# A change to a kernel

A Trainium2 kernel in raw Bass. Each change is traced through the code before it is run; then its result is given, and at the end why.

## The inputs

The reference program's inputs, by name, type and shape:

~~~text
x: float32 [8, 512, 512]
condB_theta: float32 [8]
condB_phi: float32 [8]
itok_B_34_63: int32 [8]
fside_Bx16xSxS_0: float32 [8, 16, 512, 512]
itok_B_0_15: int32 [8]
condB_dt: float32 [8]
mask_Bx1xSxS_bk0: bool [8, 1, 512, 512]
L1_cond_W_ada: float32 [512, 1024]
L1_cond_b_ada: float32 [1024]
L1_cond_Wq: float32 [512, 512]
L1_cond_bq: float32 [512]
L1_cond_Wk: float32 [512, 512]
L1_cond_bk: float32 [512]
L1_cond_Wv: float32 [512, 512]
L1_cond_bv: float32 [512]
L1_cond_Wo: float32 [512, 512]
L1_cond_bo: float32 [512]
L1_cond_W1: float32 [512, 2048]
L1_cond_b1: float32 [2048]
L1_cond_W2: float32 [2048, 512]
L1_cond_b2: float32 [512]
L1_cond_g2: float32 [512]
L1_cond_beta2: float32 [512]
L2_cond_down_W: float32 [128, 512]
L2_cond_down_b: float32 [128]
L2_cond_up_W: float32 [512, 128]
L2_cond_up_b: float32 [512]
L2_cond_expert_W: float32 [16, 128, 128]
L2_cond_expert_b: float32 [16, 128]
L2_cond_domain_emb: float32 [16, 128]
L2_cond_ln_gamma: float32 [512]
L2_cond_ln_beta: float32 [512]
L3_cond_A_grid: float32 [2, 512, 512]
L3_cond_B_grid: float32 [3, 512, 512]
~~~

## The kernel

This version passes the check below. Parts that the changes do not touch are left out, as marked.

~~~python
import math
from contextlib import ExitStack
import concourse.bass as bass
import concourse.mybir as mybir
from concourse.alu_op_type import AluOpType as ALU
ACT = mybir.ActivationFunctionType
F32 = mybir.dt.float32
F32R = mybir.dt.float32r
BF16 = mybir.dt.bfloat16
I32 = mybir.dt.int32
U8 = mybir.dt.uint8
P = 128
S = 512
D = 512
T = S // P
DT = D // P
HEADS = 16
DH = D // HEADS
GH = P // DH
GROUPS = HEADS // GH
STEPS = GROUPS * T
UNITS = STEPS * GH
# ... lines 23 to 30 left out
START = 1
# ... lines 32 to 36 left out
def apart(engine, passed):
    engine.sem_inc(passed, 1)
def identity(nc, pool, ident, zeroed):
    nc.gpsimd.memset(ident[:, :], 0.0).then_inc(zeroed, 1)
# ... lines 41 to 43 left out
def setup(nc, a, cond_dram, bias_dram):
    B = a["x"].shape[0]
    with ExitStack() as ctx:
        def sb(name, shape, dt=F32):
            return ctx.enter_context(nc.sbuf_tensor("su_" + name, shape, dt))
        def sem(name):
            return ctx.enter_context(nc.semaphore("su_" + name))
        ident = sb("ident", [P, P])
# ... lines 52 to 66 left out
        ps_t = ctx.enter_context(nc.psum_tensor("su_ps_t", [P, 512], F32))
        ps_c = ctx.enter_context(nc.psum_tensor("su_ps_c", [P, 2, 512], F32))
        ps_b = ctx.enter_context(nc.psum_tensor("su_ps_b", [P, 512], F32))
        small_in, wada_in, wo_in = sem("small_in"), sem("wada_in"), sem("wo_in")
        zeroed, ident_made, chain, waved = sem("zeroed"), sem("ident_made"), sem("chain"), sem("waved")
        turned, turned_out, cond_mm, bias_mm = sem("turned"), sem("turned_out"), sem("cond_mm"), sem("bias_mm")
        rows_done, stored = sem("rows_done"), sem("stored")
        SMALL = 7
        with nc.Block() as block:
# ... lines 76 to 92 left out
            def _(pool):
                identity(nc, pool, ident, zeroed).then_inc(ident_made, 1)
            @block.vector
            def _(dve):
# ... lines 97 to 109 left out
                then(v.tensor_scalar(turns[:, :, :], turns[:, :, :], ROUND, None, ALU.add))
                then(v.tensor_scalar(turns[:, :, :], turns[:, :, :], ROUND, None, ALU.subtract))
                for part in (TWO_PI_A, TWO_PI_B, TWO_PI_C):
                    then(v.scalar_tensor_tensor(angle[:, :, :], turns[:, :, :], -part, angle[:, :, :], ALU.mult, ALU.add))
                then(v.tensor_scalar(angle[:, 1, :], angle[:, 1, :], math.pi / 2, None, ALU.add))
# ... lines 115 to 118 left out
                v.tensor_tensor(cond[:, 0:2 * D].rearrange("b (c n) -> b c n", c=2), ps_c[0:B, :, :],
                                b_ada[:, :].rearrange("b (c n) -> b c n", c=2), ALU.add).then_inc(chain, 1)
                dve.wait_ge(chain, done[0] + 1)
                v.tensor_scalar(cond[:, 0:D], cond[:, 0:D], 1.0, None, ALU.add).then_inc(chain, 1)
# ... lines 123 to 125 left out
                v.tensor_tensor(bias[:, :], ps_b[:, :], bo[:, :], ALU.add).then_inc(rows_done, 1)
# ... lines 127 to 135 left out
            def _(pe):
                pe.wait_ge(ident_made, 1)
                pe.wait_ge(waved, 2)
                for t in range(DT):
                    last = nc.tensor.transpose(ps_t[:, t * B:(t + 1) * B], silu[:, t * P:(t + 1) * P], ident[0:B, 0:B])
                last.then_inc(turned, 1)
                pe.wait_ge(turned_out, 1)
                pe.wait_ge(wada_in, 16)
                for c in range(2):
                    for t in range(DT):
                        last = nc.tensor.matmul(ps_c[0:B, c, :], silu_t[:, t, :], w_ada[:, t, c * D:(c + 1) * D],
                                                start=(t == 0), stop=(t == DT - 1))
                last.then_inc(cond_mm, 1)
                pe.wait_ge(wo_in, 48)
                for t in range(DT):
                    last = nc.tensor.matmul(ps_b[:, :], bv[:, t:t + 1].to_broadcast([P, P]), wo[:, t, :],
                                            start=(t == 0), stop=(t == DT - 1))
                last.then_inc(bias_mm, 1)
def attention(nc, a, cond_dram, bias_dram, x1_dram):
    B = a["x"].shape[0]
    with ExitStack() as ctx:
        def sb(name, shape, dt=F32):
            return ctx.enter_context(nc.sbuf_tensor("at_" + name, shape, dt))
        def sem(name):
            return ctx.enter_context(nc.semaphore("at_" + name))
        def bank(name):
            return ctx.enter_context(nc.psum_tensor("at_" + name, [P, 512], F32))
        ident = sb("ident", [P, P])
        split = [[sb(f"{n}_{part}", [P, DT, D], F32R) for part in ("hi", "lo")] for n in ("wq", "wk", "wv")]
        wq, wk, wv = split
        wo = sb("wo", [P, DT, D])
        bq_raw, bq, bk = sb("bq_raw", [P, GROUPS]), sb("bq", [P, GROUPS]), sb("bk", [P, GROUPS])
        bo = sb("bo", [P, D])
# ... lines 169 to 175 stand in the diff
        xn = x_in
        residual = sb("residual", [P, T, D])
        mask_in = sb("mask_in", [P, T, S], U8)
        masked_add = sb("masked_add", [P, T, S], BF16)
        xt = [sb(f"xt_{part}", [P, DT, S], F32R) for part in ("hi", "lo")]
        v_sb = sb("v_sb", [P, T, D])
        q_parts = [sb(f"q_{part}", [P, S], F32R) for part in ("hi", "lo")]
        k_parts = [sb(f"k_{part}", [P, S], F32R) for part in ("hi", "lo")]
# ... lines 184 to 192 stand in the diff
        spoilt = [sb(f"spoilt{i}", [P, GH]) for i in range(2)]
        recip = [sb(f"recip{i}", [P, GH]) for i in range(2)]
        recip_b = [sb(f"recip_b{i}", [P, P]) for i in range(2)]
        ctx_t = sb("ctx_t", [P, GROUPS, S])
        ps_s = [bank(f"ps_s{i}") for i in range(2)]
        ps_p = [bank(f"ps_p{i}") for i in range(2)]
        ps_x = [bank(f"ps_x{i}") for i in range(2)]
# ... lines 200 to 206 stand in the diff
        rounded, weights_split = sem("rounded"), sem("weights_split")
        stacked = [sem(f"stacked{i}") for i in range(2)]
        job_filled = [sem(f"job_filled{i}") for i in range(2)]
        job_taken = [sem(f"job_taken{i}") for i in range(2)]
        scores_ready, scores_biased, probs_ready = sem("scores_ready"), sem("scores_biased"), sem("probs_ready")
        probs_turned = sem("probs_turned")
        turned_taken = [sem(f"turned_taken{i}") for i in range(2)]
        recip_made, recip_ready, recip_spread, recip_copied = sem("recip_made"), sem("recip_ready"), sem("recip_spread"), sem("recip_copied")
        spoil_chain = sem("spoil_chain")
        ctx_ready, ctx_taken, x1_made, x1_stored = sem("ctx_ready"), sem("ctx_taken"), sem("x1_made"), sem("x1_stored")
        JOB_V, JOB_X = 0, T + 2 * (GROUPS - 1)
        JOB_O = [JOB_X + DT + k for k in (1, 3, 4, 5)]
        JOB_Q0, JOB_K0 = JOB_X + DT, JOB_X + DT + 2
        JOBS = T + 2 * GROUPS + DT + T
        NJ = JOBS // 2
        BEFORE = JOB_X // 2
        BEHIND = (1, 3)
        PARTS = DT + 2 * GROUPS
        PART_X, PART_Q0 = 2 * (GROUPS - 1), 2 * (GROUPS - 1) + DT
# ... lines 226 to 232 stand in the diff
        def filled(b, n):
            return NJ * (b + 1) + n // 2 + 1
        def slot_q(g):
# ... lines 236 to 242 stand in the diff
            @block.sync
            def _(sp):
                for counted in job_taken:
                    sp.sem_inc(counted, BEFORE)
                for counted in [*job_taken, *turned_taken, *stacked, x1_stored, mod_chain, norm_chain]:
                    sp.sem_inc(counted, START)
                def next_inputs(n):
# ... lines 250 to 255 stand in the diff
                sp.dma_start(bq_raw[:, :], a["L1_cond_bq"].rearrange("(t p) -> p t", p=P), allow_slow_non_contiguous=True).then_inc(weights_in, 16)
                sp.dma_start(bk[:, :], a["L1_cond_bk"].rearrange("(t p) -> p t", p=P), allow_slow_non_contiguous=True).then_inc(weights_in, 16)
# ... lines 258 to 274 stand in the diff
                g_ = nc.gpsimd
                identity(nc, pool, ident, zeroed).then_inc(ident_made, 1)
# ... lines 277 to 283 stand in the diff
                    g_.tensor_tensor(rstd[:, :], rstd[:, :], power[:, :], ALU.pow).then_inc(rstd_made, 1)
                def modulate(n, t):
                    if t == 0:
                        pool.wait_ge(norm_chain, START + NORM * n + NORM)
                        pool.wait_ge(rstd_made, n + 1)
                    g_.tensor_tensor(xn[:, t, :], xn[:, t, :], cond[:, 0:D], ALU.mult).then_inc(mod_chain, 1)
                    pool.wait_ge(mod_chain, START + MOD * n + 2 + 2 * t)
                    g_.tensor_tensor(xn[:, t, :], xn[:, t, :], cond[:, D:2 * D],
                                     ALU.add).then_inc(xn_ready if t == T - 1 else mod_chain, 1)
# ... lines 293 to 300 stand in the diff
                        pool.wait_ge(x1_stored, START + 16 * b)
                    g_.tensor_tensor(residual[:, t, :], xn[:, t, :], bo[:, :], ALU.add).then_inc(residual_made, 1)
                pool.wait_ge(ident_made, 3)
                inverse_deviation(0)
                for t in range(T):
                    modulate(0, t)
                pool.wait_ge(weights_in, 16 * 7)
                pool.wait_ge(weights_split, 6)
                with pool.Fori(0, B) as b:
                    for u in range(UNITS):
# ... lines 311 to 320 stand in the diff
                    ins.then_inc(norm_chain, 1)
# ... lines 322 to 345 stand in the diff
                    yield
                ready()
                apart(dve, passed)
                for t in range(T):
                    link(v.bn_aggr(moments[:, t, :], stats[:, t, :]))
                for _ in range(8):
                    yield
                dve.wait_ge(rstd_made, n + 1)
                ready()
                for t in range(T):
                    link(v.tensor_scalar(xn[:, t, :], xn[:, t, :], moments[:, t, 0:1], rstd[:, t:t + 1],
                                         ALU.subtract, ALU.mult))
                    yield
            @block.vector
            def _(dve):
# ... lines 361 to 365 left out
                v.tensor_scalar(bq[:, :], bq_raw[:, :], DH ** -0.5, None, ALU.mult).then_inc(consts, 1)
                v.tensor_scalar(residual[:, :, :], residual[:, :, :], DH ** -0.5, None, ALU.mult).then_inc(consts, 1)
                dve.wait_ge(consts, 2)
                for k, (raw, (hi, lo)) in enumerate(zip((residual, ctx_t, v_sb), split)):
                    v.tensor_copy(hi[:, :, :], raw[:, :, :]).then_inc(weights_split, 1)
                    dve.wait_ge(weights_split, 2 * k + 1)
                    v.tensor_tensor(lo[:, :, :], raw[:, :, :], hi[:, :, :].bitcast(F32), ALU.subtract).then_inc(weights_split, 1)
                dve.wait_ge(weights_split, 6)
                def take_job(b, job, out, add=None):
                    i = job % 2
                    dve.wait_ge(job_filled[i], filled(b, job))
                    if add is not None:
                        v.tensor_tensor(out, ps_m[i][:, :], add, ALU.add).then_inc(job_taken[i], 1)
                    else:
                        v.tensor_copy(out, ps_m[i][:, :]).then_inc(job_taken[i], 1)
                def take_rest(b, job, part, hi, lo, bias=None):
                    dve.wait_ge(rounded, PARTS * b + DT + 2 + part + 1)
                    i = job % 2
                    if bias is None:
                        v.tensor_tensor(lo, ps_m[i][:, :], hi.bitcast(F32), ALU.subtract).then_inc(job_taken[i], 1)
                    else:
                        v.scalar_tensor_tensor(lo, ps_m[i][:, :], bias, hi.bitcast(F32), ALU.add,
                                               ALU.subtract).then_inc(job_taken[i], 1)
                def rest_q(b, g):
                    take_rest(b, job_q(g), 2 * g - 2, q_parts[0][:, :], q_parts[1][:, :], bq[:, g:g + 1])
                def rest_k(b, g):
                    take_rest(b, job_q(g) + 1, 2 * g - 1, k_parts[0][:, :], k_parts[1][:, :], bk[:, g:g + 1])
                def rest_of_next(b, n):
                    if n < DT:
                        take_rest(b, JOB_X + n, PART_X + n, xt[0][:, n, :], xt[1][:, n, :])
                    elif n == DT:
                        take_rest(b, JOB_Q0, PART_Q0, q_parts[0][:, :], q_parts[1][:, :], bq[:, 0:1])
                    else:
                        take_rest(b, JOB_K0, PART_Q0 + 1, k_parts[0][:, :], k_parts[1][:, :], bk[:, 0:1])
                def bias_and_max(b, u):
                    s, h = u // GH, u % GH
# ... lines 402 to 408 stand in the diff
                def take_turned(b, u):
                    s, h = u // GH, u % GH
                    dve.wait_ge(probs_turned, UNITS * b + u + 1 + RING)
                    if h == 1:
                        dve.wait_ge(ctx_ready, STEPS * b + s + 1)
                    v.tensor_copy(probs_t[s % 2][:, h, :, :].rearrange("p t k -> p (t k)"),
                                  ps_p[u % 2][:, :]).then_inc(turned_taken[u % 2], 1)
                def reciprocal(b, s):
                    dve.wait_ge(probs_ready, UNITS * b + GH * (s + 1))
                    i = s % 2
                    n = 3 * (STEPS * b + s)
                    v.tensor_scalar(spoilt[i][:, :], neg_max[i][:, :], 1.0e10, None, ALU.mult).then_inc(recip_made, 1)
                    v.reciprocal(recip[i][:, :], sums[i][:, :]).then_inc(recip_made, 1)
                    dve.wait_ge(recip_made, n + 2)
                    v.scalar_tensor_tensor(spoilt[i][:, :], neg_max[i][:, :], 1.0e10, spoilt[i][:, :],
                                           ALU.mult, ALU.subtract).then_inc(recip_made, 1)
                    dve.wait_ge(recip_made, n + 3)
                    v.tensor_tensor(recip[i][:, :], recip[i][:, :], spoilt[i][:, :], ALU.add).then_inc(recip_ready, 1)
                def take_ctx(b, s):
                    g, t = s // T, s % T
                    dve.wait_ge(recip_copied, STEPS * b + s + 1)
                    v.tensor_tensor(ctx_t[:, g, t * P:(t + 1) * P], ps_x[s % 2][:, 0:P], recip_b[s % 2][:, :],
                                    ALU.mult).then_inc(ctx_taken, 1)
                def make_mask(n):
                    dve.wait_ge(mask_landed, 16 * n + 16)
                    v.tensor_scalar(masked_add[:, :, :], mask_in[:, :, :], MASKED, None, ALU.mult).then_inc(mask_made, 1)
# ... lines 435 to 437 left out
                for i in range(2):
                    dve.wait_ge(job_taken[i], START + NJ - BEHIND[i])
                    dve.sem_inc(job_taken[i], BEHIND[i])
                with dve.Fori(0, B) as b:
                    for t in (1, 3):
                        take_job(b, JOB_V + t, v_sb[:, t, :])
                    norm = None
                    for t in range(slot_o(T - 1) + 2):
                        if 0 <= t - TAKE < UNITS and (t - TAKE) % 2:
                            take_turned(b, t - TAKE)
                        if t < UNITS:
                            bias_and_max(b, t)
                        if t - 3 >= 0 and t - 3 < UNITS and (t - 3) % GH == GH - 1:
                            reciprocal(b, (t - 3) // GH)
                        for g in range(1, GROUPS):
                            if t == slot_q(g) + 4:
                                rest_q(b, g)
                            if t == slot_q(g) + 8:
# ... lines 456 to 465 stand in the diff
                        for n, slot in enumerate([*range(SLOT_X, SLOT_X + DT), SLOT_Q0 + 3, SLOT_K0 + 3]):
                            if t == slot + 1:
                                rest_of_next(b, n)
                        for j in range(T):
                            if t == slot_o(j) + 1:
                                dve.wait_ge(residual_made, T * b + T)
                                take_job(b, JOB_O[j], residual[:, j, :], add=residual[:, j, :])
            @block.scalar
            def _(act):
                def take_job(b, job, out):
                    i = job % 2
                    act.wait_ge(job_filled[i], filled(b, job))
                    nc.scalar.copy(out, ps_m[i][:, :]).then_inc(job_taken[i], 1)
                def round_job(b, job, out, bias=0.0):
                    i = job % 2
                    act.wait_ge(job_filled[i], filled(b, job))
                    nc.scalar.activation(out, ps_m[i][:, :], ACT.Identity, bias=bias).then_inc(rounded, 1)
                def round_q(b, g):
                    act.wait_ge(stacked[0], START + STACKS * (GROUPS * b + g))
                    round_job(b, job_q(g), q_parts[0][:, :], bq[:, g:g + 1])
                def round_k(b, g):
                    act.wait_ge(stacked[1], START + STACKS * (GROUPS * b + g))
                    round_job(b, job_q(g) + 1, k_parts[0][:, :], bk[:, g:g + 1])
                def round_next(b, n):
                    if n < DT:
                        round_job(b, JOB_X + n, xt[0][:, n, :])
                    elif n == DT:
                        act.wait_ge(stacked[0], START + STACKS * GROUPS * (b + 1))
                        round_job(b, JOB_Q0, q_parts[0][:, :], bq[:, 0:1])
                    else:
                        act.wait_ge(stacked[1], START + STACKS * GROUPS * (b + 1))
                        round_job(b, JOB_K0, k_parts[0][:, :], bk[:, 0:1])
# ... lines 498 to 504 stand in the diff
                    s, h = u // GH, u % GH
                    act.wait_ge(probs_turned, UNITS * b + u + 1 + RING)
                    if h == 0:
                        act.wait_ge(ctx_ready, STEPS * b + s + 1)
                    nc.scalar.copy(probs_t[s % 2][:, h, :, :].rearrange("p t k -> p (t k)"),
                                   ps_p[u % 2][:, :]).then_inc(turned_taken[u % 2], 1)
                def copy_recip(b, s):
# ... lines 512 to 532 stand in the diff
                    for t in range(slot_o(T - 1) + 1):
                        if 0 <= t - TAKE < UNITS and (t - TAKE) % 2 == 0:
                            take_turned(b, t - TAKE)
                        if t < UNITS:
                            exponent(b, t)
                        for g in range(1, GROUPS):
                            if t == slot_q(g) + 4:
# ... lines 540 to 553 stand in the diff
                        act.wait_ge(job_taken[i], START + NJ * (b + 1) + NJ)
                    act.dma_start(x1_dram[b].rearrange("(p t) d -> p t d", t=T), residual[:, :, :]).then_inc(x1_stored, 16)
            @block.tensor
            def _(pe):
                def job(b, n, products, quarters=range(4)):
                    i = n % 2
                    if quarters[0] == 0:
                        pe.wait_ge(job_taken[i], START + NJ * (b + 1) + n // 2)
                    share = len(products) // 4
                    for k in range(share * quarters[0], share * (quarters[-1] + 1)):
                        lhs, rhs = products[k]
                        last = nc.tensor.matmul(ps_m[i][:, :], lhs, rhs, start=(k == 0), stop=(k == len(products) - 1))
                    if quarters[-1] == 3:
                        last.then_inc(job_filled[i], 1)
                def parts(left, l_at, right, r_at):
                    return [(left[i][l_at], right[j][r_at]) for i, j in ((0, 0), (0, 1), (1, 0))]
                def project(b, w, n, g, quarters=range(4)):
                    cols = slice(g * P, (g + 1) * P)
                    job(b, n, [pair for t in range(DT)
                               for pair in parts(w, (slice(None), t, cols), xt, (slice(None), t, slice(None)))],
                        quarters)
                def scores(b, u):
                    s, h = u // GH, u % GH
                    g, t = s // T, s % T
                    if s % T == 0 and h == 0:
                        for i in range(2):
                            pe.wait_ge(stacked[i], START + STACKS * (GROUPS * b + g + 1))
                    if u >= 2:
                        pe.wait_ge(scores_biased, UNITS * b + u - 1)
                    nc.tensor.matmul(ps_s[u % 2][:, :], q_stack[g % 2][:, h, t * P:(t + 1) * P], k_stack[g % 2][:, h, :],
                                     start=True, stop=True).then_inc(scores_ready, 1)
                def turn(b, u):
                    s, h = u // GH, u % GH
                    pe.wait_ge(probs_ready, UNITS * b + u + 1)
# ... lines 588 to 594 stand in the diff
                    if t == 0:
                        for i in range(2):
                            pe.wait_ge(turned_taken[i], START + (UNITS // 2) * b + 2 * s + 2)
                        pe.wait_ge(ctx_taken, STEPS * b + s + 1)
                    for h in range(GH):
                        col = g * P + h * DH
                        last = nc.tensor.matmul(ps_x[s % 2][h * DH:(h + 1) * DH, 0:P], v_sb[:, t, col:col + DH],
                                                probs_t[s % 2][:, h, t, :], start=(t == 0), stop=(t == T - 1))
                    if t < T - 1:
                        return
                    last.then_inc(ctx_ready, 1)
                    pe.wait_ge(recip_ready, STEPS * b + s + 1)
                    for h in range(GH):
                        last = nc.tensor.matmul(ps_x[s % 2][h * DH:(h + 1) * DH, P:2 * P],
                                                recip[s % 2][:, h:h + 1].to_broadcast([P, DH]), ident[:, :],
                                                start=True, stop=True)
                    last.then_inc(recip_spread, 1)
                def turn_x(b, t):
                    i = t % 2
                    if t == 0:
                        pe.wait_ge(xn_ready, b + 2)
                    pe.wait_ge(job_taken[i], START + NJ * (b + 1) + (JOB_X + t) // 2)
                    for j in range(T):
                        last = nc.tensor.transpose(ps_m[i][:, j * P:(j + 1) * P], xn[:, j, t * P:(t + 1) * P], ident[:, :])
                    last.then_inc(job_filled[i], 1)
                def first_group(b, which, quarters=range(4)):
                    if which == 0 and quarters[0] == 0:
                        for i in range(2):
                            pe.wait_ge(job_taken[i], START + NJ * (b + 1) + (JOB_X + DT) // 2)
                    project(b, (wq, wk)[which], (JOB_Q0, JOB_K0)[which], 0, quarters)
# ... lines 625 to 627 left out
                pe.sem_inc(probs_turned, RING)
# ... lines 629 to 638 left out
                with pe.Fori(0, B) as b:
                    for j in range(T):
                        job(b, JOB_V + j, [pair for t in range(DT)
                                           for pair in parts(xt, (slice(None), t, slice(j * P, (j + 1) * P)),
                                                             wv, (slice(None), t, slice(None)))])
                    for t in range(slot_o(T - 1) + 1):
                        if t < UNITS:
                            scores(b, t)
                        if 0 <= t - TURN < UNITS:
                            turn(b, t - TURN)
                        s, part = (t - CONTEXT) // GH, (t - CONTEXT) % GH
                        if 0 <= s < STEPS:
                            context(b, s, part)
                        for g in range(1, GROUPS):
                            part = t - slot_q(g)
# ... lines 654 to 662 left out
                        for j in range(T):
                            if t == slot_o(j):
                                pe.wait_ge(ctx_taken, STEPS * b + STEPS - T + j + 1 + 2)
                                job(b, JOB_O[j], [(ctx_t[:, g, j * P:(j + 1) * P], wo[:, g, :]) for g in range(GROUPS)])
def feed_forward(nc, a, x1_dram, y_dram):
    B = a["x"].shape[0]
    with ExitStack() as ctx:
        def sb(name, shape, dt=F32):
            return ctx.enter_context(nc.sbuf_tensor("ff_" + name, shape, dt))
        def sem(name):
            return ctx.enter_context(nc.semaphore("ff_" + name))
        def bank(name):
            return ctx.enter_context(nc.psum_tensor("ff_" + name, [P, 512], F32))
        ident = sb("ident", [P, P])
# ... lines 677 to 704 left out
        weights_in, zeroed, ident_made = sem("weights_in"), sem("zeroed"), sem("ident_made")
        pick_chain, picked, consts = sem("pick_chain"), sem("picked"), sem("consts")
        setup_mm, setup_taken = sem("setup_mm"), sem("setup_taken")
        x1_landed, norm_chain, rstd_made, hidden_ready = sem("x1_landed"), sem("norm_chain"), sem("rstd_made"), sem("hidden_ready")
        filled = [sem(f"filled{i}") for i in range(4)]
        taken = [sem(f"taken{i}") for i in range(4)]
        x1_base, expert_chain = sem("x1_base"), sem("expert_chain")
        x2_base, y_chain, rstd_y_made, y_ready, y_stored = sem("x2_base"), sem("y_chain"), sem("rstd_y_made"), sem("y_ready"), sem("y_stored")
        passed = sem("passed")
        eps_chain, gamma_done = sem("eps_chain"), sem("gamma_done")
# ... lines 715 to 721 left out
        NORM = 3 * T
        Y_NORM = 3 * T
        WEIGHTS = 16
        with nc.Block() as block:
            @block.sync
            def _(sp):
                for counted in [*taken, y_stored, x2_base]:
                    sp.sem_inc(counted, START)
# ... lines 730 to 756 left out
                sp.wait_ge(y_stored, START + 16 * B)
                sp.wait_ge(x1_landed, 16 * B + 16)
            @block.gpsimd
            def _(pool):
                g_ = nc.gpsimd
                identity(nc, pool, ident, zeroed).then_inc(ident_made, 1)
                g_.memset(eps[:, :], EPS).then_inc(ident_made, 1)
                pool.wait_ge(ident_made, 2)
                g_.memset(power[:, :], -0.5).then_inc(eps_chain, 1)
                def inverse_deviation(n, out, source, ready, chain_before, made):
                    pool.wait_ge(ready, chain_before)
                    pool.wait_ge(eps_chain, n)
                    g_.tensor_tensor(out[:, :], source[:, :, 1], eps[:, :], ALU.add).then_inc(eps_chain, 1)
                    pool.wait_ge(eps_chain, n + 1)
                    g_.tensor_tensor(out[:, :], out[:, :], power[:, :], ALU.pow).then_inc(made, 1)
                def base_of_x2(b):
                    pool.wait_ge(norm_chain, NORM * b + NORM)
                    pool.wait_ge(x2_base, START + b)
                    pool.wait_ge(taken[(JOB_UP + T - 1) % 4], START + NJ * b)
                    g_.tensor_tensor(x2[:, :, :], x1[:, :, :], b2[:, :].unsqueeze(1).to_broadcast([P, T, D]),
                                     ALU.add).then_inc(x1_base, 1)
                pool.wait_ge(weights_in, 16 * WEIGHTS)
                inverse_deviation(1, rstd, moments, norm_chain, 2 * T, rstd_made)
                with pool.Fori(0, B) as b:
                    base_of_x2(b)
                    inverse_deviation(2 * b + 2, rstd, moments, norm_chain, NORM * b + NORM + 2 * T, rstd_made)
                    pool.wait_ge(filled[(JOB_X + DT - 1) % 4], NJ * b + (JOB_X + DT - 1) // 4 + 1)
                    g_.tensor_tensor(x2[:, :, :], x2[:, :, :], up_b[:, :].unsqueeze(1).to_broadcast([P, T, D]),
                                     ALU.add).then_inc(x2_base, 1)
# ... lines 786 to 788 left out
                    g_.tensor_tensor(y[:, :, :], y[:, :, :], gamma[:, :].unsqueeze(1).to_broadcast([P, T, D]),
                                     ALU.mult).then_inc(gamma_done, 1)
                    pool.wait_ge(gamma_done, b + 1)
                    g_.tensor_tensor(y[:, :, :], y[:, :, :], beta[:, :].unsqueeze(1).to_broadcast([P, T, D]),
                                     ALU.add).then_inc(y_ready, 1)
# ... lines 794 to 800 left out
            def normalise(dve, v, out, source, moments, rstd, chain):
                for t in range(T):
                    v.tensor_scalar(out[:, t, :], source[:, t, :], moments[:, t, 0:1], rstd[:, t:t + 1],
                                    ALU.subtract, ALU.mult).then_inc(chain, 1)
            @block.vector
            def _(dve):
# ... lines 807 to 836 left out
                with dve.Fori(0, B) as b:
                    def take(job):
                        dve.wait_ge(filled[job % 4], NJ * b + job // 4 + 1)
                        return ps[job % 4][:, :]
                    for t in range(1, DT, 2):
                        v.tensor_scalar(ht[:, t, :], take(JOB_H + t), g2[:, t:t + 1], beta2[:, t:t + 1],
                                        ALU.mult, ALU.add).then_inc(taken[(JOB_H + t) % 4], 1)
# ... lines 844 to 847 left out
                    v.tensor_scalar(expert[0][:, :], ident[:, :], pick_now[:, EXPERTS:EXPERTS + 1], None,
                                    ALU.mult).then_inc(expert_chain, 1)
                    for e in range(EXPERTS):
                        dve.wait_ge(expert_chain, E + 3 + e)
                        v.scalar_tensor_tensor(expert[(e + 1) % 2][:, :], experts_t[:, e, :], pick_now[:, e:e + 1],
                                               expert[e % 2][:, :], ALU.mult, ALU.add).then_inc(expert_chain, 1)
# ... lines 854 to 856 left out
                    for i in range(4):
                        dve.wait_ge(filled[i], NJ * b + 1)
                    normalise(dve, v, hidden, x1, moments, rstd, norm_chain)
                    dve.wait_ge(x1_base, b + 1)
                    for t in range(T):
                        v.tensor_tensor(x2[:, t, :], take(JOB_2 + t), x2[:, t, :], ALU.add).then_inc(taken[(JOB_2 + t) % 4], 1)
                    for t in range(1, DT, 2):
                        v.tensor_copy(x2t[:, t, :], take(JOB_X + t)).then_inc(taken[(JOB_X + t) % 4], 1)
                    v.tensor_scalar(mixed[:, :], take(JOB_MIX), shift_now[:, :], None, ALU.add).then_inc(taken[JOB_MIX % 4], 1)
                    dve.wait_ge(x2_base, START + b + 1)
                    dve.wait_ge(y_stored, START + 16 * b)
                    for t in range(T):
                        v.tensor_tensor(y[:, t, :], take(JOB_UP + t), x2[:, t, :], ALU.add).then_inc(taken[(JOB_UP + t) % 4], 1)
                    for t in range(T):
                        dve.wait_ge(taken[(JOB_UP + t) % 4], START + NJ * b + (JOB_UP + t) // 4 + 1)
# ... lines 872 to 874 left out
                    for job in EMPTY:
                        dve.wait_ge(filled[job % 4], NJ * b + job // 4 + 1)
                        dve.sem_inc(taken[job % 4], 1)
            @block.scalar
            def _(act):
                act.wait_ge(weights_in, 16 * WEIGHTS)
                with act.Fori(0, B) as b:
                    def take(job):
                        act.wait_ge(filled[job % 4], NJ * b + job // 4 + 1)
# ... lines 884 to 890 left out
                    for t in range(0, DT, 2):
                        nc.scalar.copy(x2t[:, t, :], take(JOB_X + t)).then_inc(taken[(JOB_X + t) % 4], 1)
# ... lines 893 to 895 left out
            def _(pe):
                pe.wait_ge(weights_in, 16 * WEIGHTS)
                pe.wait_ge(ident_made, 1)
                for k in range(6):
                    if k >= 4:
                        pe.wait_ge(setup_taken, k - 3)
                    for i in range(4):
                        source = down[:, i * P:(i + 1) * P] if k == 0 else up[:, i, :] if k == 1 else experts[:, 4 * (k - 2) + i, :]
                        last = nc.tensor.transpose(ps[k % 4][:, i * P:(i + 1) * P], source, ident[:, :])
                    last.then_inc(setup_mm, 1)
# ... lines 906 to 911 left out
                with pe.Fori(0, B) as b:
# ... lines 913 to 917 left out
                    def product(job, pairs):
                        free(job)
                        for k, (lhs, rhs) in enumerate(pairs):
                            last = nc.tensor.matmul(ps[job % 4][:, :], lhs, rhs, start=(k == 0), stop=(k == len(pairs) - 1))
                        last.then_inc(filled[job % 4], 1)
                    def turn(job, source):
                        for t in range(DT):
                            free(job + t)
                            for j in range(T):
                                last = nc.tensor.transpose(ps[(job + t) % 4][:, j * P:(j + 1) * P],
# ... lines 928 to 950 left out
def stencil(nc, a, y_dram, edge_dram, ghost_dram, out_dram):
    B = a["x"].shape[0]
    W = D + 2
    with ExitStack() as ctx:
        def sb(name, shape, dt=F32):
            return ctx.enter_context(nc.sbuf_tensor("st_" + name, shape, dt))
        def sem(name):
            return ctx.enter_context(nc.semaphore("st_" + name))
# ... lines 959 to 982 left out
        passed = sem("passed")
        LINKS = 24
        with nc.Block() as block:
# ... lines 986 to 1021 left out
            def _(pool):
                g_ = nc.gpsimd
# ... lines 1024 to 1036 left out
            def _(dve):
# ... lines 1038 to 1053 left out
                with dve.Fori(0, B) as b:
                    k = [0]
                    def link(ins):
                        ins.then_inc(dve_chain, 1)
                        k[0] += 1
                    def ready():
                        dve.wait_ge(dve_chain, START + LINKS * b + k[0])
# ... lines 1061 to 1123 left out
def program(nc, a, out_dram):
    B = a["x"].shape[0]
# ... lines 1126 to 1147 left out
~~~

## The check

Each version is built for the chip and then run in the instruction-level simulator with its race detector on. The run must end, and the outputs must be finite and agree with the reference within bounds. A version can fail by a data race, a semaphore race, a deadlock, NaN or inf, wrong values, a read of memory that it has not written, or a refusal by the build. The simulator fills memory that was never written with NaN and refuses most reads of bytes that still belong to an earlier tile.

## Change 1, to the kernel above

~~~diff
--- before.py
+++ after.py
@@ -169,7 +169,7 @@
         power, eps = sb("power", [P, T]), sb("eps", [P, T])
         x_in = sb("x_in", [P, T, D])
         cond = sb("cond", [P, COND])
-        rot_a, rot_b = sb("rot_a", [P, D]), sb("rot_b", [P, D])
+        rot_a, rot_b = sb("rot_a", [P, P]), sb("rot_b", [P, P])
         stats = sb("stats", [P, T, 6])
         moments = sb("moments", [P, T, 2])
         rstd = sb("rstd", [P, T])
@@ -184,9 +184,10 @@
         KR = 3 * DH
         q_stack = [sb(f"q_stack{i}", [KR, GH, S], F32R) for i in range(2)]
         k_stack = [sb(f"k_stack{i}", [KR, GH, S], F32R) for i in range(2)]
-        RING = 8
+        SLOTS = 4
+        RING = SLOTS * GH
         passed = ctx.enter_context(nc.semaphore("at_passed"))
-        probs = [sb(f"probs{i}", [P, S]) for i in range(RING)]
+        probs = sb("probs", [P, RING, S])
         probs_t = [sb(f"probs_t{i}", [P, GH, T, P]) for i in range(2)]
         neg_max = [sb(f"neg_max{i}", [P, GH]) for i in range(2)]
         sums = [sb(f"sums{i}", [P, GH]) for i in range(2)]
@@ -200,7 +201,7 @@
         ps_m = [bank(f"ps_m{i}") for i in range(2)]
         weights_in, zeroed, ident_made, consts = sem("weights_in"), sem("zeroed"), sem("ident_made"), sem("consts")
         x_landed, cond_landed, mask_landed = sem("x_landed"), sem("cond_landed"), sem("mask_landed")
-        bias_landed = [sem(f"bias_landed{i}") for i in range(RING)]
+        bias_landed = [sem(f"bias_landed{i}") for i in range(SLOTS)]
         mask_made, bias_masked = sem("mask_made"), sem("bias_masked")
         norm_chain, rstd_made, xn_ready, residual_made = sem("norm_chain"), sem("rstd_made"), sem("xn_ready"), sem("residual_made")
         mod_chain = sem("mod_chain")
@@ -226,7 +227,7 @@
         TURN, TAKE, CONTEXT, SPREAD = 3, 4, 9, 12
         STACKS = 16 * 3 * GH
         MOD = 2 * T
-        NORM = 8 + 3 * T
+        NORM = 8 * T + 3 * T
         bias_dram_tiles = a["fside_Bx16xSxS_0"].rearrange("b h (p t) k -> b h t p k", t=T)
         def job_q(g):
             return T + 2 * (g - 1)
@@ -236,7 +237,7 @@
             return max((g - 1) * T * GH - 5, 0)
         def slot_o(j):
             return (STEPS - T + j) * GH + SPREAD + 3
-        STACK_RATE = (0, 3, 2, 2)
+        STACK_AT = (2, 3, 6, 10)
         SLOT_X = slot_o(0) - 6
         SLOT_Q0, SLOT_K0 = SLOT_X + DT, SLOT_X + DT + 4
         with nc.Block() as block:
@@ -250,6 +251,15 @@
                     sp.dma_start(x_in[:, :, :], a["x"][n].rearrange("(p t) d -> p t d", t=T)).then_inc(x_landed, 16)
                     sp.dma_start(cond[:, :], cond_dram[n].partition_broadcast(P)).then_inc(cond_landed, 16)
                     sp.dma_start(mask_in[:, :, :], a["mask_Bx1xSxS_bk0"][n, 0].rearrange("(p t) k -> p t k", t=T)).then_inc(mask_landed, 16)
+                def stack(b, g, which):
+                    parts, out, order = ((q_parts, q_stack, (0, 0, 1)), (k_parts, k_stack, (0, 1, 0)))[which]
+                    job = job_q(g) + which if g else (JOB_Q0, JOB_K0)[which]
+                    sp.wait_ge(job_taken[job % 2], START + filled(b if g else b - 1, job))
+                    apart(sp, passed)
+                    for h in range(GH):
+                        for row, part in enumerate(order):
+                            sp.dma_start(out[g % 2][row * DH:(row + 1) * DH, h, :].bitcast(F32),
+                                         parts[part][h * DH:(h + 1) * DH, :].bitcast(F32)).then_inc(stacked[which], 16)
                 next_inputs(0)
                 for w, n in ((residual, "Wq"), (ctx_t, "Wk"), (v_sb, "Wv"), (wo, "Wo")):
                     sp.dma_start(w[:, :, :], a["L1_cond_" + n].rearrange("(t p) n -> p t n", p=P)).then_inc(weights_in, 16)
@@ -258,17 +268,23 @@
                 sp.dma_start(bo[:, :], bias_dram).then_inc(weights_in, 16)
                 with sp.Fori(0, B) as b:
                     following = sp.snap((b + 1) % B)
-                    for u in range(UNITS):
-                        s, h = u // GH, u % GH
-                        if u == 16:
+                    for s in range(STEPS):
+                        sp.wait_ge(probs_turned, UNITS * b + GH * s + GH)
+                        apart(sp, passed)
+                        g, t, slot = s // T, s % T, s % SLOTS
+                        sp.dma_start(probs[:, slot * GH:(slot + 1) * GH, :],
+                                     bias_dram_tiles[b, g * GH:(g + 1) * GH, t].rearrange("h p k -> p h k")).then_inc(bias_landed[slot], 16)
+                        if s == 4:
                             sp.wait_ge(residual_made, T * b + T)
                             apart(sp, passed)
                             sp.wait_ge(mask_made, b + 1)
                             apart(sp, passed)
                             next_inputs(following)
-                        sp.wait_ge(probs_turned, UNITS * b + u + 1)
-                        apart(sp, passed)
-                        sp.dma_start(probs[u % RING][:, :], bias_dram_tiles[b, (s // T) * GH + h, s % T]).then_inc(bias_landed[u % RING], 16)
+                        for g in range(GROUPS):
+                            if s == STACK_AT[g]:
+                                stack(b, g, 0)
+                            if s == STACK_AT[g] + 1:
+                                stack(b, g, 1)
                 sp.wait_ge(x1_stored, START + 16 * B)
             @block.gpsimd
             def _(pool):
@@ -277,7 +293,7 @@
                 g_.memset(power[:, :], -0.5).then_inc(ident_made, 1)
                 g_.memset(eps[:, :], EPS).then_inc(ident_made, 1)
                 def inverse_deviation(n):
-                    pool.wait_ge(norm_chain, START + NORM * n + 8 + 2 * T)
+                    pool.wait_ge(norm_chain, START + NORM * n + NORM - T)
                     pool.wait_ge(mod_chain, START + MOD * n)
                     g_.tensor_tensor(rstd[:, :], moments[:, :, 1], eps[:, :], ALU.add).then_inc(mod_chain, 1)
                     pool.wait_ge(mod_chain, START + MOD * n + 1)
@@ -293,8 +309,9 @@
                 def mask_unit(b, u):
                     if u == 0:
                         pool.wait_ge(mask_made, b + 1)
-                    pool.wait_ge(bias_landed[u % RING], 16 * (UNITS // RING) * b + 16 * (u // RING + 1))
-                    g_.tensor_tensor(probs[u % RING][:, :], probs[u % RING][:, :], masked_add[:, (u // GH) % T, :],
+                    if u % GH == 0:
+                        pool.wait_ge(bias_landed[u // GH % SLOTS], 16 * (STEPS // SLOTS) * b + 16 * (u // RING + 1))
+                    g_.tensor_tensor(probs[:, u % RING, :], probs[:, u % RING, :], masked_add[:, (u // GH) % T, :],
                                      ALU.add).then_inc(bias_masked, 1)
                 def residual_of(b, t):
                     if t == 0:
@@ -311,10 +328,10 @@
                         mask_unit(b, u)
                         if 6 <= u < 6 + T:
                             residual_of(b, u - 6)
-                        if u == 30:
+                        if u == 31:
                             inverse_deviation(b + 1)
-                        if u >= 43 and (u - 43) % 3 == 0 and (u - 43) // 3 < T:
-                            modulate(b + 1, (u - 43) // 3)
+                        if u >= 44 and (u - 44) % 3 == 0 and (u - 44) // 3 < T:
+                            modulate(b + 1, (u - 44) // 3)
             def norm_steps(dve, v, n):
                 k = [0]
                 def link(ins):
@@ -322,24 +339,22 @@
                     k[0] += 1
                 def ready():
                     dve.wait_ge(norm_chain, START + NORM * n + k[0])
-                x4 = x_in[:, :, :].rearrange("p t (f c) -> p (t f) c", c=4)
-                y4 = xn[:, :, :].rearrange("p t (f c) -> p (t f) c", c=4)
+                x4 = x_in[:, :, :].rearrange("p t (f c) -> p t f c", c=4)
+                y4 = xn[:, :, :].rearrange("p t (f c) -> p t f c", c=4)
                 sin, cos = cond[:, 2 * D:2 * D + 2], cond[:, 2 * D + 2:2 * D + 4]
-                for c in range(2):
-                    first, second = x4[:, :, 2 * c], x4[:, :, 2 * c + 1]
-                    ready()
-                    if c == 0:
-                        dve.wait_ge(x_landed, 16 * n + 16)
-                        dve.wait_ge(cond_landed, 16 * n + 16)
-                    link(v.tensor_scalar(rot_a[:, :], second, sin[:, c:c + 1], None, ALU.mult))
-                    yield
-                    link(v.tensor_scalar(rot_b[:, :], first, sin[:, c:c + 1], None, ALU.mult))
-                    yield
-                    ready()
-                    link(v.scalar_tensor_tensor(y4[:, :, 2 * c], first, cos[:, c:c + 1], rot_a[:, :], ALU.mult, ALU.add))
-                    yield
-                    link(v.scalar_tensor_tensor(y4[:, :, 2 * c + 1], second, cos[:, c:c + 1], rot_b[:, :], ALU.mult, ALU.subtract))
-                    yield
+                dve.wait_ge(x_landed, 16 * n + 16)
+                dve.wait_ge(cond_landed, 16 * n + 16)
+                for t in range(T):
+                    for c in range(2):
+                        first, second = x4[:, t, :, 2 * c], x4[:, t, :, 2 * c + 1]
+                        ready()
+                        link(v.tensor_scalar(rot_a[:, :], second, sin[:, c:c + 1], None, ALU.mult))
+                        link(v.tensor_scalar(rot_b[:, :], first, sin[:, c:c + 1], None, ALU.mult))
+                        yield
+                        ready()
+                        link(v.scalar_tensor_tensor(y4[:, t, :, 2 * c], first, cos[:, c:c + 1], rot_a[:, :], ALU.mult, ALU.add))
+                        link(v.scalar_tensor_tensor(y4[:, t, :, 2 * c + 1], second, cos[:, c:c + 1], rot_b[:, :], ALU.mult, ALU.subtract))
+                        yield
                 ready()
                 for t in range(T):
                     link(v.bn_stats(stats[:, t, :], xn[:, t, :]))
@@ -402,7 +417,7 @@
                     dve.wait_ge(scores_ready, UNITS * b + u + 1)
                     dve.wait_ge(bias_masked, UNITS * b + u + 1)
                     apart(dve, passed)
-                    tile = probs[u % RING][:, :].rearrange("p (k t) -> p t k", t=T)
+                    tile = probs[:, u % RING, :].rearrange("p (k t) -> p t k", t=T)
                     v.tensor_tensor_reduce(tile, ps_s[u % 2][:, :].rearrange("p (t k) -> p t k", t=T), tile,
                                            -1.0, 3.0e38, ALU.add, ALU.min,
                                            neg_max[s % 2][:, h:h + 1]).then_inc(scores_biased, 1)
@@ -456,10 +471,12 @@
                                 rest_k(b, g)
                         if t >= SPREAD + 1 and (t - SPREAD - 1) % GH == 0 and (t - SPREAD - 1) // GH < STEPS:
                             take_ctx(b, (t - SPREAD - 1) // GH)
-                        if t == 14:
+                        if t == 16:
                             norm = norm_steps(dve, v, b + 1)
                         if norm:
                             next(norm, None)
+                            if t % 2:
+                                next(norm, None)
                         if t == UNITS:
                             dve.wait_ge(bias_masked, UNITS * b + UNITS)
                             make_mask(b + 1)
@@ -498,7 +515,7 @@
                 def exponent(b, u):
                     s, h = u // GH, u % GH
                     act.wait_ge(scores_biased, UNITS * b + u + 1)
-                    tile = probs[u % RING][:, :]
+                    tile = probs[:, u % RING, :]
                     nc.scalar.activation(tile, tile, ACT.Exp, scale=-1.0, bias=neg_max[s % 2][:, h:h + 1],
                                          accum_out=sums[s % 2][:, h:h + 1]).then_inc(probs_ready, 1)
                 def take_turned(b, u):
@@ -512,21 +529,9 @@
                     act.wait_ge(recip_spread, STEPS * b + s + 1)
                     act.wait_ge(ctx_taken, STEPS * b + s + 1)
                     nc.scalar.copy(recip_b[s % 2][:, :], ps_x[s % 2][:, P:2 * P]).then_inc(recip_copied, 1)
-                def stack(b, g, which, first, last):
-                    parts, out, order = ((q_parts, q_stack, (0, 0, 1)), (k_parts, k_stack, (0, 1, 0)))[which]
-                    if first == 0:
-                        job = job_q(g) + which if g else (JOB_Q0, JOB_K0)[which]
-                        act.wait_ge(job_taken[job % 2], START + filled(b, job))
-                    for copy in range(first, last):
-                        h, row = copy // 3, copy % 3
-                        part = order[row]
-                        act.dma_start(out[g % 2][row * DH:(row + 1) * DH, h, :].bitcast(F32),
-                                      parts[part][h * DH:(h + 1) * DH, :].bitcast(F32)).then_inc(stacked[which], 16)
                 act.wait_ge(consts, 1)
                 for n in range(DT + 2):
                     round_next(-1, n)
-                for which in range(2):
-                    stack(-1, 0, which, 0, 3 * GH)
                 with act.Fori(0, B) as b:
                     for t in (0, 2):
                         take_job(b, JOB_V + t, v_sb[:, t, :])
@@ -540,14 +545,9 @@
                                 round_q(b, g)
                             if t == slot_q(g) + 8:
                                 round_k(b, g)
-                            k = STACK_RATE[g] * (t - slot_q(g) - 5)
-                            if 0 <= k < 6 * GH:
-                                stack(b, g, k // (3 * GH), k % (3 * GH), k % (3 * GH) + STACK_RATE[g])
                         for n, slot in enumerate([*range(SLOT_X, SLOT_X + DT), SLOT_Q0 + 3, SLOT_K0 + 3]):
                             if t == slot + 1:
                                 round_next(b, n)
-                            if t == slot + 2 and n >= DT:
-                                stack(b, 0, n - DT, 0, 3 * GH)
                         if t >= SPREAD + 1 and (t - SPREAD - 1) % GH == 0 and (t - SPREAD - 1) // GH < STEPS:
                             copy_recip(b, (t - SPREAD - 1) // GH)
                     for i in range(2):
@@ -588,7 +588,7 @@
                     pe.wait_ge(turned_taken[u % 2], START + (UNITS // 2) * b + u // 2)
                     for t in range(T):
                         last = nc.tensor.transpose(ps_p[u % 2][:, t * P:(t + 1) * P],
-                                                   probs[u % RING][:, t:S:T], ident[:, :])
+                                                   probs[:, u % RING, t:S:T], ident[:, :])
                     last.then_inc(probs_turned, 1)
                 def context(b, s, t):
                     g = s // T
~~~

### Trace

1. The hunks in order.
 - `rot_a`, `rot_b` shrink from [P, D] to [P, P].
 - `probs` becomes one [P, 16, S] tensor, with SLOTS = 4 and RING = 16.
 - `bias_landed` has 4 semaphores. NORM goes from 20 to 44. `STACK_AT = (2, 3, 6, 10)` replaces `STACK_RATE`.
 - `stack` moves from ACT to SP. SP loads bias one step (four heads) at a time.
 - Pool: new norm threshold, one bias wait per step, inverse at u = 31, modulate at 44, 47, 50, 53.
 - `norm_steps` rotates per t; it starts at t = 16 with an extra advance on odd t.
 - DVE, ACT and PE index `probs[:, u % RING, ...]`.

2. Space, bytes per partition, taking the unseen COND as 2D+4.
 - ident 512, splits 49152, wo 8192, small bq/bk 48, bo 2048, power/eps 32, x_in 8192, cond 4112, rot 1024, stats/moments/rstd 144: 73456.
 - residual 8192, mask_in 2048, masked_add 4096, xt 16384, v_sb 8192, q/k parts 8192: 120560.
 - Stacks 32768, probs 32768, probs_t 16384: 202480. Small pairs 128, recip_b 1024, ctx_t 8192: 211824.
 - The Trainium skill gives 224 KiB less 16 KiB of descriptor scratch, about 208 KiB. That leaves roughly 1 KiB. Rounding small tensors to 32 bytes adds about 240, to 64 bytes about 784; both fit. The margin is narrow, and the allocator's own small constants are not visible.

3. Bias ring. SP waits `UNITS * b + GH * s + GH` on `probs_turned`, preset by `pe.sem_inc(probs_turned, RING)` = 16. At b=0, s=0..3 need 4..16, already met. s=4 needs 20: units 0..3 turned, exactly slot 0's old owners. s=15 needs 64: units 0..47. The next batch's s=0 needs 68: units 48..51. Each slot is free before it is written.

4. Does Pool see its own bias? The wait is 64b + 16(u//16 + 1). Slot 1 at u=4 waits 16, at u=20 waits 32, at u=52 waits 64. Four loads per slot per batch give 64. A slot's next load follows its turning, hence its masking, so increments of two loads cannot mix. Source `h p k -> p h k` is [128, 4, 512], matching the destination; the last dimension stays contiguous.

5. Stack data. `take_rest` waits for `rounded`, writes the low part and increments `job_taken`; SP waits on that, so both parts are complete. For g=1, job 4: START+10(b+1)+3, met by V0, V2 and job 4. For g=0, jobs 14 and 16 both use `job_taken[0]`: START+10b+8 and +9. At b=0 the preset 5 plus X jobs 10 and 12 gives 7, Q0 gives 8, K0 gives 9. DVE's `sem_inc` of BEHIND[0]=1 comes only after 9 is seen, so it cannot stand in for K0. The expression `b - 1` enters as NJ*((b-1)+1); its intermediate is -1 at b=0 but the result is 0.

6. Can `q_stack` be overwritten while scores read it?
 - stack(b,0) at s=2 follows `probs_turned` 64b+12, units through 59 of the previous batch; group 2 ended at 47. PE matmuls complete in program order.
 - stack(b,1) at s=3 needs 64b+16: all of group 3.
 - stack(b,2) at s=6 shows only units 0..11 turned, yet units 12..15 read buffer 0. The job wait covers the rest: slot_q(2)=11, so `rest_q` stands at DVE t=15 after `bias_and_max(b, 15)`, which waited `scores_ready` for 15.
 - stack(b,3) at s=10 likewise follows DVE t=31 (slot_q(3)=27).
 The K stacks come later still. This suspicion is closed by `dve.wait_ge(scores_ready, UNITS * b + u + 1)`.

7. `stacked` counts: 12 DMAs of 16 make 192. Group g of batch b is set 4b+g+1, the value PE awaits. Can two sets be in flight together? `round_q(b, g)` waits START+192(4b+g) before it makes the data that lets the next set issue; `round_next(b, ...)` waits 768(b+1), and b=-1 waits START. Sets are serial, and the parts are not overwritten while DMAs read them. Removed with ACT's stack was only its own job wait, which SP now carries.

8. Deadlock over SP's order. s=2: stack Q0; s=3: K0, then Q of group 1, which waits DVE t=4 and needs only biases already issued. s=4 loads bias, waits `residual_made` (Pool u=6..9, biases 1 and 2) and mask, then inputs, then K1 at DVE t=8. s=6 waits turns through 11 and DVE t=15; s=7, turns through 15 and DVE t=19; s=10, DVE t=31; s=11, DVE t=35. Biases at those points are steps 3, 4, 7, 8, all issued. PE needs stacks at u=16, 32, 48, later than each. In batch 0 the prelude makes Q0/K0 without the stacks. No cycle is found.

9. Norm counts. Per t and c there are four links: 32, plus bn_stats 4, aggr 4, scale 4: 44 = NORM. Pool waits NORM-T=40 for the moments. Per (t, c) slice, x4 is [P,128] and fits rot. `ready()` separates sin products from the in-place writes, and the next pair's `ready()` guards rot reuse. The second write reads only odd columns, untouched by the first.

10. Norm timing. Calls through t=17+2j number 3j+3. Segment 21 (aggr) runs at t=29; Pool's inverse waits after mask 31, so DVE can reach 29. Segment 29 waits `rstd_made` at t=35, while Pool resumes from 31 once aggr is done. Scaling ends at t=37, before modulate at 44. Modulate ends at u=53, before SLOT_X=57. At t=16 DVE waits for x; SP issues it at s=4 after DVE t≤8 work. The unprinted prelude draining of norm 0 is not judged.

11. End: all stack sets are awaited by PE, biases by Pool, the extra inputs by DVE's norm and mask. `neg_max` reuse at unit 4s+8 follows reciprocal(s) at t=4s+6, independent of the ring.

12. Weighing: no fault follows from the printed lines. The riskiest new access is SP's write of `q_stack[0]` for group 2, closed by job 6's `job_taken` wait behind DVE's `scores_ready` wait. Residual doubt is the roughly 1 KiB of free SBUF. The forecast is a pass.

Verdict before the run: it passes the check (chance of passing: 83 in 100).

### Result

The version failed with a data race.

~~~text
RaceCondition: Single-core race (core 0)
READ(at_x_in) without proper synchronization with prior op WRITE(at_x_in) which is Pool instruction #22, but this READ is only synchronized with Pool instructions through #21.
Prior Instruction I-512 :  PL TensorTensor wait:S[at_mod_chain]>=9 out=[dt.float32@at_x_in_set+1536:[[2048, 128], [1, 512]]] in=[dt.float32@at_x_in_set+1536:[[2048, 128], [1, 512]], dt.float32@at_cond_set+512:[[1028, 128], [1, 512]]] op=AluOpType.add  update:S[at_xn_ready]++1
Current Instruction I-548 :  PL TensorTensor out=[dt.float32@at_residual_set+1536:[[2048, 128], [1, 512]]] in=[dt.float32@at_x_in_set+1536:[[2048, 128], [1, 512]], dt.float32@at_bo_set:[[512, 128], [1, 512]]] op=AluOpType.add  update:S[at_residual_made]++1
~~~

## Trying a fix

I-512 is the `ALU.add` of `modulate(0, 3)`, Pool #22, the only one that signals `xn_ready`, not `mod_chain`. Its own `mod_chain` wait of 9 covers Pool through #21. I-548 is `residual_of(0, 3)` at u=9: it reads the same `xn[:, 3, :]`, and Pool never waited on `xn_ready`. The old RING of 8 hid this: the load of unit 8 waited `probs_turned` 9, beyond the preset 8, so unit 0 was turned, behind PE work that used `xn`, and Pool's unit 8 bias wait inherited that order. `RING = SLOTS * GH` presets 16, while step 2's load needs only 12, so that chain first forms at u=16. Pool needs completion of `modulate(b, 3)` before the residual. A wait of b + 1 in `residual_of` gives it directly and keeps the ring; `residual_made` then carries it to SP's reload too.

~~~diff
--- before.py
+++ after.py
@@ -316,4 +316,5 @@
                 def residual_of(b, t):
                     if t == 0:
+                        pool.wait_ge(xn_ready, b + 1)
                         pool.wait_ge(x1_stored, START + 16 * b)
                     g_.tensor_tensor(residual[:, t, :], xn[:, t, :], bo[:, :], ALU.add).then_inc(residual_made, 1)
~~~

`modulate(0)` before the loop and one `modulate(b + 1)` per batch make `xn_ready` exactly b + 1 at the wait. The next increment comes later on Pool, at u=53, so neither a deadlock nor a semaphore race follows. No space is added. The reloads of `x_in` and `cond` stay behind `residual_made`. The remaining risk is another order that the shorter ring supplied, perhaps in a left-out line; the printed stack, norm and bias chains carry their own waits. Chance of passing: 82 in 100.

The patched version passed the check.

The run confirms the patch: the reported pair is gone and no fault hidden behind it appeared, though the patched version was not run on a chip. The wait orders the reported pair and keeps the whole change. "first forms at u=16" holds for batch 0 only; in later batches step 1's load, at u=4, already carries the order. "behind PE work that used `xn`" rests, for batch 0, on PE's left-out prelude. Waiting only at t = 3 would also cover the slice.

## Why change 1 failed

The deciding rule is the message's: a read on the same engine needs a wait or an explicit drain that covers the write. Before the change, the chain through `bias_landed`, `probs_turned` and PE's wait on `xn_ready` (likely in the left-out prelude for batch 0) supplied it. For b of at least 1 it still does: the s = 1 load needs unit 55 of the previous batch, turned at t = 58, after `turn_x` at t = 57, if the left-out call stands at `SLOT_X`.

On a chip, the Trainium skill's GPSIMD reference limits the hazard to partitions written by a different Q7 core. Both operands start at partition 0 over 128 partitions, so the cores match, with 13 Pool instructions between them. Only the checker objects; not run on a chip.

The trace in hindsight. Step 3 computed the decisive fact, "At b=0, s=0..3 need 4..16, already met", but asked only whether slots were free. Step 4 asked whether Pool saw its bias data. Neither asked what else the old `bias_landed` wait had ordered.

No step visited `residual_of` reading `xn` after `modulate(0, t)`; step 8 used its timing solely against deadlock, and step 10 followed `xn` no further than "Modulate ends at u=53, before SLOT_X=57". The printed `ALU.add).then_inc(xn_ready if t == T - 1 else mod_chain, 1)` shows that slice 3 leaves the chain, and no printed Pool wait of the failing version names `xn_ready`.

Step 12's "no fault follows from the printed lines" therefore does not stand. Its chosen risk, `q_stack[0]`, was not the reported pair. The space, the stack counts and the norm segments are unchanged in the patched version, which passed.

To carry over. When a change deepens a ring or raises its preset, list every access that the old ring wait ordered indirectly, including an engine's reads of its own writes, and find the wait or chain of waits that still orders each, in the first iteration as well as in later ones. Check especially a chain whose last instruction increments a different semaphore.
